# A change to a kernel

A Trainium2 kernel in raw Bass. Each change is traced through the code before it is run; then its result is given, and at the end why.

## The kernel

This version passes the check below. Parts that the changes do not touch are left out, as marked.

~~~python
import numpy as np
import concourse.bass as bass
from concourse import mybir
from contextlib import ExitStack
def gnn_stack(nc, x, adj, adj_t, w_qkv, w_proj, b_proj, gamma, beta_ln, w_q, w_k, w_v_t,
              w_gat, a_gat, beta_gat, w_out, b_out, out):
    f32 = mybir.dt.float32
    f32r = mybir.dt.float32r
    bf16 = mybir.dt.bfloat16
    ALU = mybir.AluOpType
    ACT = mybir.ActivationFunctionType
    AX = mybir.AxisListType
    B, N, D = x.shape
    H = 8
    HD = D // H
    C = D // 128
    PAIRS = B // 2
    RG = 128 // HD
    HC = H // RG
    W33 = HD + 1
    SCALE = float(HD) ** -0.5
    EPS = 1e-5
    MASKED = -1e30
    STREAMS = 6
    x_pairs = x.rearrange("(t b) n d -> t n b d", b=2)
    out_pairs = out.rearrange("(t b) n d -> t n b d", b=2)
    ctx = ExitStack()
    with ctx:
        def sb(name, shape, dt=f32):
            return ctx.enter_context(nc.sbuf_tensor(name, shape, dt))
        def sem(name):
            return ctx.enter_context(nc.semaphore(name))
        def parts(name, shape):
            return [sb(f"{name}_{part}", shape, f32r) for part in ("hi", "lo")]
        adj_sb = sb("adj_sb", [128, N])
        adj_t_sb = sb("adj_t_sb", [128, N])
        w_qkv_sb = sb("w_qkv_sb", [128, C, 3 * D])
# ... lines 38 to 49 left out
        w_qk_p = parts("w_qk", [128, C, D])
        a_gat_bc = sb("a_gat_bc", [128, 2, D])
        b_proj_bc = sb("b_proj_bc", [128, D])
        gamma_bc = sb("gamma_bc", [128, D])
# ... lines 54 to 72 left out
        NORMS = 5
        LN_O = 4
# ... lines 75 to 80 left out
        h_t = [parts(f"h_t{k}", [128, C, 2 * N]) for k in range(3)]
        h_t1_full = sb("h_t1_full", [128, C, 2 * N])
# ... lines 83 to 85 left out
        BC = 2 * HC
# ... lines 87 to 97 left out
        rel = sb("rel", [128, 2, N])
        rel_sq = sb("rel_sq", [128, 2, N])
        sum_sq = sb("sum_sq", [128, 2])
        inv_norm = sb("inv_norm", [128, 2])
        hw = sb("hw", [128, 2, D])
        s_prod = sb("s_prod", [128, 2, 2, D])
        s_sb = sb("s_sb", [128, 2, 2])
        e_sum = sb("e_sum", [128, 2, N])
        e_leaky = sb("e_leaky", [128, 2, N])
        e_mask = sb("e_mask", [128, 2, N])
        e_neg_max = sb("e_neg_max", [128, 2])
        att = sb("att", [128, 2, N])
        att_sum = sb("att_sum", [128, 2])
# ... lines 111 to 117 left out
        mid = ctx.enter_context(nc.psum_tensor("mid", [128, BC, 512], f32))
        bank4 = ctx.enter_context(nc.psum_tensor("bank4", [128, 512], f32))
        bank5 = ctx.enter_context(nc.psum_tensor("bank5", [128, 512], f32))
        bank6 = ctx.enter_context(nc.psum_tensor("bank6", [128, 512], f32))
        bank7 = ctx.enter_context(nc.psum_tensor("bank7", [128, 512], f32))
# ... lines 123 to 135 left out
        h_hi_ready = [sem(f"h_hi_ready{k}") for k in range(3)]
        h_lo_ready = [sem(f"h_lo_ready{k}") for k in range(3)]
        xb_ready, h1_full_ready = sem("xb_ready"), sem("h1_full_ready")
        q_psum, k_psum, v0_psum = sem("q_psum"), sem("k_psum"), sem("v0_psum")
        q_ready, k_ready, v0_ready = sem("q_ready"), [sem(f"k_ready{i}") for i in range(2)], sem("v0_ready")
# ... lines 141 to 145 left out
        o_res_ready, o_gam_ready, x1_ready = sem("o_res_ready"), sem("o_gam_ready"), sem("x1_ready")
        g_psum, g_ready, v1_psum, v1_ready = sem("g_psum"), sem("g_ready"), sem("v1_psum"), sem("v1_ready")
        rel_psum, rel_ready, rel_sq_ready = sem("rel_psum"), sem("rel_ready"), sem("rel_sq_ready")
        sum_sq_psum, sum_sq_ready, inv_norm_ready = sem("sum_sq_psum"), sem("sum_sq_ready"), sem("inv_norm_ready")
        rel_v_psum, x2_ready = sem("rel_v_psum"), sem("x2_ready")
        hw_psum, hw_ready, s_ready = sem("hw_psum"), sem("hw_ready"), sem("s_ready")
        s2_psum, e_sum_ready, e_leaky_ready, e_mask_ready, e_max_ready = (
            sem("s2_psum"), sem("e_sum_ready"), sem("e_leaky_ready"), sem("e_mask_ready"), sem("e_max_ready"))
        att_ready, att_inv_ready, att_norm_ready, att_t_psum, att_t_ready = (
            sem("att_ready"), sem("att_inv_ready"), sem("att_norm_ready"), sem("att_t_psum"), sem("att_t_ready"))
        u_psum, u_exp_ready, x2_exp_ready, x3_ready, x3b_ready = (
            sem("u_psum"), sem("u_exp_ready"), sem("x2_exp_ready"), sem("x3_ready"), sem("x3b_ready"))
        shift3_ready, h3_ready, y_t_psum, y_hi_ready, y_lo_ready, y_psum, x4_ready = (
            sem("shift3_ready"), sem("h3_ready"), sem("y_t_psum"), sem("y_hi_ready"), sem("y_lo_ready"),
            sem("y_psum"), sem("x4_ready"))
        block = ctx.enter_context(nc.Block())
        def done(p, n=1):
            return (p + 1) * n
        def wait_before(eng, s, p, n=1):
            if not isinstance(p, int) or p > 0:
                eng.wait_ge(s, p * n)
        def streams(t):
            return [0 <= t - s < PAIRS for s in range(STREAMS)]
        def run(eng, step):
            for t in range(STREAMS):
                step(t, t % 2, streams(t))
            with eng.Fori(STREAMS, PAIRS - 1, 2) as t:
                step(t, 0, [True] * STREAMS)
                step(t + 1, 1, [True] * STREAMS)
            for t in range(PAIRS, PAIRS + STREAMS - 1):
                step(t, t % 2, streams(t))
        def both(row):
            return row[:].unsqueeze(1).to_broadcast([128, 2, row.shape[-1]])
        CONSTS = [
            (adj_sb, adj),
            (w_q_sb, w_q.rearrange("(c p) n -> p c n", p=128)),
            (w_k_sb, w_k.rearrange("(c p) n -> p c n", p=128)),
            (w_qkv_sb, w_qkv.rearrange("(c p) n -> p c n", p=128)),
            (adj_t_sb, adj_t),
            (w_proj_sb, w_proj.rearrange("(c p) n -> p c n", p=128)),
            (w_v_sb, w_v_t.rearrange("(c p) n -> p c n", p=128)),
# ... lines 187 to 191 left out
            (b_out_bc, b_out.partition_broadcast(128)),
            (a_gat_bc, a_gat.partition_broadcast(128)),
            (beta_gat_bc, beta_gat.partition_broadcast(128)),
        ]
        ALL_CONSTS = 16 * len(CONSTS)
        SPLIT = [(w_qkv_sb, w_qkv_p), (w_proj_sb, w_proj_p), (w_v_sb, w_v_p), (w_gat_sb, w_gat_p),
                 (w_out_sb, w_out_p), (w_qk_sb, w_qk_p)]
        def keys_apart(eng, p, half):
            eng.wait_ge(k_psum, done(p))
            for r in range(half * RG // 2, (half + 1) * RG // 2):
                at = slice(r * HD, (r + 1) * HD)
                dst, src = k_diag[at, :, r, :], bank6[at, :].rearrange("p (h n) -> p h n", h=HC)
                last = eng.tensor_copy(dst, src) if half else eng.activation(dst, src, ACT.Copy)
            last.then_inc(k_ready[half], 1)
        @block.sync
        def _(sp):
            for i in range(2):
                sp.dma_start(x0[:, i], x_pairs[i]).then_inc(x_in[i], 16)
            for dst, src in CONSTS:
                sp.dma_start(dst[:], src).then_inc(const_in, 16)
            def step(t, par, load, store):
                p1, p5 = t - 1, t - 5
                peeled = isinstance(t, int)
                if load:
                    sp.wait_ge(z_ready[0], done(p1))
                    sp.wait_ge(xb_ready, done(p1))
                    sp.dma_start(x0[:, 1 - par], x_pairs[p1 + 2] if peeled else x_pairs[bass.ds(p1 + 2, 1)][0])\
                      .then_inc(x_in[1 - par], 16)
                if store:
                    sp.wait_ge(x4_ready, done(p5))
                    sp.dma_start(out_pairs[p5] if peeled else out_pairs[bass.ds(p5, 1)][0],
                                 x4[:, 1 - par]).then_inc(x_out[1 - par], 16)
            for t in range(STREAMS):
# ... lines 225 to 230 left out
            for i in range(2):
                sp.wait_ge(x_out[i], 16 * (PAIRS // 2))
        @block.tensor
        def _(pe):
            def product(dst, lhs_t, rhs, pick_l, pick_r):
                terms = [(c, a, b) for c in range(C) for a, b in ((0, 0), (0, 1), (1, 0))]
                for n, (c, a, b) in enumerate(terms):
                    last = pe.matmul(dst, pick_l(lhs_t[a], c), pick_r(rhs[b], c),
                                     start=n == 0, stop=n == len(terms) - 1)
                return last
            def transposes(dst, src, k):
                for b in range(2):
                    for c in range(C):
                        last = pe.transpose(dst[:, (c * 2 + b) * N:(c * 2 + b + 1) * N],
                                            src[:, b, c * 128:(c + 1) * 128], ident[:])
                last.then_inc(h_t_psum[k], 1)
            def rows(dst, h, w, w0, signal):
                for b in range(2):
                    last = product(dst[:, b * D:(b + 1) * D], h, w,
                                   lambda a, c: a[:, c, b * N:(b + 1) * N], lambda a, c: a[:, c, w0:w0 + D])
                last.then_inc(signal, 1)
            def columns(dst, w, w0, h, signal):
                for j in range(C):
                    last = product(dst[:, j * 2 * N:(j + 1) * 2 * N], w, h,
                                   lambda a, c: a[:, c, w0 + j * 128:w0 + (j + 1) * 128], lambda a, c: a[:, c])
                last.then_inc(signal, 1)
# ... lines 257 to 266 left out
            def step(t, par, on):
# ... lines 268 to 271 left out
                def transpose_probs(s):
                    pe.wait_ge(probs_ready, done(p2, BC) - (BC - 1 - s))
                    for r in range(RG):
                        last = pe.transpose(mid[:, s, r * N:(r + 1) * N], probs[:, s, r], ident[:])
                    last.then_inc(probs_t_psum, 1)
                def scores(b):
                    for hc in range(HC):
                        s = b * HC + hc
                        pe.matmul(mid[:, s], ident_b[:], mask_b[:].unsqueeze(1).to_broadcast([128, RG, N]),
                                  start=True, stop=False)
                        last = pe.matmul(mid[:, s], q_t[:, par, hc, b * N:(b + 1) * N],
                                         k_diag[:, hc, :, b * N:(b + 1) * N], start=False, stop=True)
                    last.then_inc(scores_psum, 1)
                def heads_times_values(b):
                    pe.wait_ge(probs_t_ready, done(p2, BC) - HC * (1 - b))
                    for h in range(H):
                        last = pe.matmul(mid[:, b, h * W33:(h + 1) * W33], probs_t[:, b * HC + h // RG, h % RG],
                                         v0[:, par, b, h], start=True, stop=True)
                    last.then_inc(heads_psum, 1)
# ... lines 291 to 296 left out
                if front:
                    pe.wait_ge(h_hi_ready[0], done(p1))
                    pe.wait_ge(h_lo_ready[0], done(p1))
                    if on_before[3]:
                        wait_before(pe, x2_ready, p3, 2)
                    elif on_before[1]:
                        wait_before(pe, k_ready[0], p1)
                        wait_before(pe, k_ready[1], p1)
                    columns(bank6, w_qkv_p, 0, h_t[0], q_psum)
                if relation:
# ... lines 307 to 311 left out
                    last.then_inc(o_psum, 1)
                if front:
                    pe.wait_ge(q_ready, done(p1))
                    rows(bank6, h_t[0], w_qkv_p, 2 * D, v0_psum)
                if gat:
                    pe.wait_ge(z_ready[2], done(p4))
                    wait_before(pe, x3_ready, p4)
                    transposes(bank4, z[2], 2)
                if middle:
                    wait_before(pe, o_lo_ready, p2)
                    wait_before(pe, o_ready, p2)
                    scores(1)
                if middle:
                    transpose_probs(0)
                if last_layer:
                    pe.wait_ge(h3_ready, done(p5))
                    if on_before[0]:
                        pe.wait_ge(h_lo_ready[0], done(p1))
                    elif on_before[3]:
                        wait_before(pe, v1_ready, p3)
                    else:
                        wait_before(pe, x4_ready, p5)
                    for c in range(C):
                        for b in range(2):
                            last = pe.matmul(bank7[:, (c * 2 + b) * N:(c * 2 + b + 1) * N],
                                             h3[:, b, c * 128:(c + 1) * 128], adj_t_sb[:], start=True, stop=True)
                    last.then_inc(y_t_psum, 1)
                if middle:
                    transpose_probs(1)
                if gat:
                    pe.wait_ge(h_hi_ready[2], done(p4))
                    pe.wait_ge(h_lo_ready[2], done(p4))
                    rows(bank4, h_t[2], w_gat_p, 0, hw_psum)
                if front:
                    pe.wait_ge(v0_ready, done(p1))
                    columns(bank6, w_qkv_p, D, h_t[0], k_psum)
                if relation:
                    pe.wait_ge(z_ready[1], done(p3))
                    wait_before(pe, sum_sq_ready, p3)
                    transposes(bank5, z[1], 1)
                if last_layer:
                    pe.wait_ge(y_hi_ready, done(p5))
                    pe.wait_ge(y_lo_ready, done(p5))
                    rows(bank7, y_t, w_out_p, 0, y_psum)
                if middle:
                    transpose_probs(2)
                if gat:
                    pe.wait_ge(s_ready, done(p4, 4))
                    pe.wait_ge(hw_ready, done(p4))
                    for b in range(2):
                        last = pe.transpose(bank4[:, 256 + b * N:256 + (b + 1) * N],
                                            s_sb[:, b, 1:2].to_broadcast([128, 128]), ident[:])
                    last.then_inc(s2_psum, 1)
                if middle:
                    transpose_probs(3)
                if relation:
                    pe.wait_ge(h_hi_ready[1], done(p3))
                    pe.wait_ge(h_lo_ready[1], done(p3))
                    columns(bank5, w_qk_p, 0, h_t[1], g_psum)
                if relation:
                    if last_layer:
                        pe.wait_ge(x4_ready, done(p5))
                    elif entry or on_before[0]:
                        pe.wait_ge(h_lo_ready[0], done(p1))
                    rows(bank7, h_t[1], w_v_p, 0, v1_psum)
                if relation:
                    pe.wait_ge(g_ready, done(p3))
                    for b in range(2):
                        for c in range(C):
                            last = pe.matmul(bank5[:, b * N:(b + 1) * N], h_t1_full[:, c, b * N:(b + 1) * N],
                                             g_t[:, c, b * N:(b + 1) * N], start=c == 0, stop=c == C - 1)
                    last.then_inc(rel_psum, 1)
                if middle:
                    heads_times_values(0)
                if gat:
                    pe.wait_ge(att_norm_ready, done(p4, 2))
                    for b in range(2):
                        last = pe.transpose(bank4[:, b * N:(b + 1) * N], att_norm[:, b], ident[:])
                    last.then_inc(att_t_psum, 1)
                if relation:
                    if front:
                        pe.wait_ge(k_ready[0], done(p1))
                        pe.wait_ge(k_ready[1], done(p1))
                    elif on_before[3]:
                        wait_before(pe, x2_ready, p3, 2)
                    pe.wait_ge(v1_ready, done(p3))
                    pe.wait_ge(rel_ready, done(p3))
                    for b in range(2):
                        last = pe.matmul(bank6[:, b * D:(b + 1) * D], rel[:, b], v1[:, b], start=True, stop=True)
                    last.then_inc(rel_v_psum, 1)
                if gat:
                    pe.wait_ge(att_t_ready, done(p4))
                    for b in range(2):
                        last = pe.matmul(bank4[:, b * D:(b + 1) * D], att_t[:, b], hw[:, b], start=True, stop=True)
                    last.then_inc(u_psum, 1)
                if relation:
                    pe.wait_ge(rel_sq_ready, done(p3))
                    for b in range(2):
                        last = pe.matmul(bank5[:, 256 + b:257 + b], rel_sq[:, b], ones[:], start=True, stop=True)
                    last.then_inc(sum_sq_psum, 1)
                if middle:
                    heads_times_values(1)
                if entry:
                    pe.wait_ge(z_ready[0], done(p0))
                    if relation:
                        pe.wait_ge(v1_ready, done(p3))
                    elif on_before[0]:
                        wait_before(pe, h_lo_ready[0], p0)
                    transposes(bank7, z[0], 0)
                if middle:
                    for b in range(2):
                        pe.wait_ge(o_heads_ready, done(p2, 2) - (1 - b))
                        for c in range(C):
                            last = pe.transpose(mid[:, 2, (b * C + c) * N:(b * C + c + 1) * N],
                                                o_heads[:, b, c * 128:(c + 1) * 128], ident[:])
                    last.then_inc(o_t_psum, 1)
            run(pe, step)
        @block.scalar
        def _(act):
            act.wait_ge(const_in, ALL_CONSTS)
            for w, (hi, _) in SPLIT[:-1]:
                act.activation(hi[:], w[:], ACT.Copy).then_inc(w_hi_ready, 1)
            act.wait_ge(folded, 1)
            act.activation(w_qk_sb[:], bank4[:], ACT.Copy).then_inc(folded_ready, 1)
            act.activation(w_qk_p[0][:], bank4[:], ACT.Copy).then_inc(w_hi_ready, 1)
            def step(t, par, on):
                p0, p1, p2, p3, p4, p5 = [t - s for s in range(STREAMS)]
                entry, front, middle, relation, gat, last_layer = on
                def relu_hi(k, p, bank, users):
                    act.wait_ge(h_t_psum[k], done(p))
                    for psum in users:
                        wait_before(act, psum, p)
                    act.activation(h_t[k][0][:], bank[:], ACT.Relu).then_inc(h_hi_ready[k], 1)
                def exps(s):
                    if s % 2 == 0:
                        act.wait_ge(max_ready, done(p2, 2) - (1 - s // 2))
                    wait_before(act, probs_t_psum, p2, BC)
                    for r in range(RG):
                        last = act.activation(probs[:, s, r], mid[:, s, r * N:(r + 1) * N], ACT.Exp,
                                              bias=neg_max[:, s, r:r + 1])
                    last.then_inc(probs_ready, 1)
                def copy_probs_t(s):
                    act.wait_ge(probs_t_psum, done(p2, BC) - (BC - 1 - s))
                    wait_before(act, heads_psum, p2, 2)
                    act.activation(probs_t[:, s], mid[:, s], ACT.Copy).then_inc(probs_t_ready, 1)
                if front:
                    act.wait_ge(q_psum, done(p1))
                    act.activation(q_t[:, 1 - par], bank6[:], ACT.Copy, scale=SCALE).then_inc(q_ready, 1)
                if middle:
                    exps(0)
                if gat:
                    relu_hi(2, p4, bank4, [hw_psum])
                if last_layer:
                    act.wait_ge(shift3_ready, done(p5))
                    wait_before(act, y_t_psum, p5)
                    for b in range(2):
                        last = act.activation(h3[:, b], x3_up[:, 1 - par, b], ACT.Relu, bias=shift3[:, b:b + 1],
                                              scale=rstd[:, 3, b:b + 1])
                    last.then_inc(h3_ready, 1)
                if front:
                    act.wait_ge(v0_psum, done(p1))
                    act.activation(v0[:, 1 - par, :, :, 0:HD], bank6[:].rearrange("p (b h d) -> p b h d", b=2, h=H),
                                   ACT.Copy).then_inc(v0_ready, 1)
                if middle:
                    exps(1)
                if last_layer:
                    act.wait_ge(y_t_psum, done(p5))
                    wait_before(act, y_psum, p5)
                    act.activation(y_t[0][:], bank7[:], ACT.Copy).then_inc(y_hi_ready, 1)
                if middle:
                    copy_probs_t(0)
                if middle:
                    copy_probs_t(1)
                if gat:
                    act.wait_ge(hw_psum, done(p4))
                    act.activation(hw[:], bank4[:], ACT.Copy).then_inc(hw_ready, 1)
                if middle:
                    exps(2)
                if relation:
                    relu_hi(1, p3, bank5, [v1_psum])
                    wait_before(act, rel_psum, p3)
                    act.activation(h_t1_full[:], bank5[:], ACT.Relu).then_inc(h1_full_ready, 1)
                if middle:
                    exps(3)
                if gat:
                    act.wait_ge(s2_psum, done(p4))
                    for b in range(2):
                        act.activation(e_sum[:, b], bank4[:, 256 + b * N:256 + (b + 1) * N], ACT.Identity,
                                       bias=s_sb[:, b, 0:1]).then_inc(e_sum_ready, 1)
                if middle:
                    copy_probs_t(2)
                if middle:
                    copy_probs_t(3)
                if relation:
                    act.wait_ge(g_psum, done(p3))
                    act.activation(g_t[:], bank5[:], ACT.Copy).then_inc(g_ready, 1)
                if front:
                    keys_apart(act, p1, 0)
                if relation:
                    act.wait_ge(v1_psum, done(p3))
                    act.activation(v1[:], bank7[:], ACT.Copy).then_inc(v1_ready, 1)
                if gat:
                    act.wait_ge(e_max_ready, done(p4))
                    wait_before(act, att_norm_ready, p4, 2)
                    for b in range(2):
                        act.activation(att[:, b], e_mask[:, b], ACT.Exp, bias=e_neg_max[:, b:b + 1],
                                       accum_out=att_sum[:, b:b + 1]).then_inc(att_ready, 1)
                if gat:
                    act.wait_ge(att_t_psum, done(p4))
                    act.activation(att_t[:], bank4[:, 0:2 * N], ACT.Copy).then_inc(att_t_ready, 1)
                if gat:
                    act.wait_ge(u_psum, done(p4))
                    wait_before(act, x2_exp_ready, p4)
                    act.activation(u_exp[:].rearrange("p b d -> p (b d)"), bank4[:], ACT.Exp).then_inc(u_exp_ready, 1)
                if entry:
                    relu_hi(0, p0, bank7, [k_psum])
                if middle:
                    act.wait_ge(o_t_psum, done(p2))
                    act.activation(o_t[0][:], mid[:, 2], ACT.Copy).then_inc(o_hi_ready, 1)
            run(act, step)
        @block.vector
        def _(dve):
            dve.wait_ge(const_in, ALL_CONSTS)
            dve.tensor_scalar(mask_b[:], adj_sb[:], 0.0, MASKED, ALU.is_equal, ALU.mult).then_inc(mask_made, 1)
            dve.wait_ge(ident_made, 2)
            dve.tensor_scalar(beta_ident[:], ident[:], beta_gat_bc[:], None, ALU.mult).then_inc(gat_consts_made, 1)
            dve.tensor_scalar(b_out_less[:], b_out_bc[:], -1.0, None, ALU.add).then_inc(gat_consts_made, 1)
            dve.wait_ge(gat_consts_made, 2)
            for n, (w, (hi, lo)) in enumerate(SPLIT):
                dve.wait_ge(w_hi_ready, n + 1)
                if w is w_qk_sb:
                    dve.wait_ge(folded_ready, 1)
                dve.tensor_tensor(lo[:], w[:], hi[:].bitcast(f32), ALU.subtract).then_inc(w_lo_ready, 1)
            def moments(k, p, src):
                wait_before(dve, ln_rstd[k], p)
                for b in range(2):
                    dve.bn_stats(stats[:, k, b], src[:, b]).then_inc(ln_stats[k], 1)
                dve.wait_ge(ln_stats[k], done(p, 2))
                dve.memset(turn[:], 0.0)
                for b in range(2):
                    dve.bn_aggr(mean_var[:, k, b], stats[:, k, b]).then_inc(ln_moments[k], 1)
            def normalize(k, p, dst, src, signal):
                dve.wait_ge(ln_rstd[k], done(p))
                for b in range(2):
                    last = dve.tensor_scalar(dst[:, b], src[:, b], mean_var[:, k, b, 0:1], rstd[:, k, b:b + 1],
                                             ALU.subtract, ALU.mult)
                last.then_inc(signal, 1)
            def relu_lo(k, p, bank):
                dve.wait_ge(h_hi_ready[k], done(p))
                dve.scalar_tensor_tensor(h_t[k][1][:].rearrange("p c n -> p (c n)"), bank[:], 0.0,
                                         h_t[k][0][:].rearrange("p c n -> p (c n)").bitcast(f32),
                                         ALU.max, ALU.subtract).then_inc(h_lo_ready[k], 1)
            def step(t, par, on):
                p0, p1, p2, p3, p4, p5 = [t - s for s in range(STREAMS)]
                entry, front, middle, relation, gat, last_layer = on
                def maxima(half):
                    dve.wait_ge(scores_psum, done(p2, 2) - (1 - half))
                    if half == 0:
                        wait_before(dve, probs_ready, p2, BC)
                    at = slice(2 * half, 2 * half + 2)
                    dve.tensor_reduce(neg_max[:, at], mid[:, at].rearrange("p s (r m) -> p s r m", m=N),
                                      op=ALU.max, axis=AX.X, negate=True).then_inc(max_ready, 1)
                def divide_heads(b):
                    heads = mid[:, b, 0:H * W33].rearrange("p (h d) -> p h d", h=H)
                    dve.wait_ge(heads_psum, done(p2, 2) - (1 - b))
                    dve.reciprocal(inv_sum[:, b], heads[:, :, HD]).then_inc(inv_sum_ready, 1)
                    dve.wait_ge(inv_sum_ready, done(p2, 2) - (1 - b))
                    wait_before(dve, o_t_psum, p2)
                    dve.tensor_tensor(o_heads[:, b].rearrange("p (h d) -> p h d", h=H), heads[:, :, 0:HD],
                                      inv_sum[:, b].unsqueeze(2).to_broadcast([128, H, HD]), ALU.mult)\
                       .then_inc(o_heads_ready, 1)
                if middle:
                    maxima(0)
                if gat:
                    wait_before(dve, h_t_psum[2], p4)
                    normalize(2, p4, z[2], x2[:, par], z_ready[2])
                if relation:
                    dve.wait_ge(o_psum, done(p3))
                    wait_before(dve, o_res_ready, p3)
                    dve.tensor_tensor(o[:], mid[:, 3].rearrange("p (b d) -> p b d", b=2), both(b_proj_bc), ALU.add)\
                       .then_inc(o_ready, 1)
                if last_layer:
                    dve.wait_ge(ln_rstd[3], done(p5))
                    wait_before(dve, h3_ready, p5)
                    dve.scalar_tensor_tensor(shift3[:], mean_var[:, 3, :, 0], -1.0, rstd[:, 3], ALU.mult, ALU.mult)\
                       .then_inc(shift3_ready, 1)
                if relation:
                    dve.wait_ge(o_ready, done(p3))
                    moments(LN_O, p3, o)
                if relation:
                    dve.wait_ge(ln_moments[LN_O], done(p3, 2))
                    for b in range(2):
                        last = dve.scalar_tensor_tensor(o_gam[:, b], o[:, b], mean_var[:, LN_O, b, 0:1], gamma_bc[:],
                                                        ALU.subtract, ALU.mult)
                    last.then_inc(o_gam_ready, 1)
                if gat:
                    relu_lo(2, p4, bank4)
                if relation:
                    dve.wait_ge(o_gam_ready, done(p3))
                    dve.wait_ge(ln_rstd[LN_O], done(p3))
                    dve.wait_ge(o_res_ready, done(p3))
                    for b in range(2):
                        dve.scalar_tensor_tensor(x1[:, 1 - par, b], o_gam[:, b], rstd[:, LN_O, b:b + 1], o_res[:, b],
                                                 ALU.mult, ALU.add).then_inc(x1_ready, 1)
                if relation:
                    dve.wait_ge(x1_ready, done(p3, 2))
                    moments(1, p3, x1[:, 1 - par])
                if middle:
                    maxima(1)
                if relation:
                    wait_before(dve, h_t_psum[1], p3)
                    normalize(1, p3, z[1], x1[:, 1 - par], z_ready[1])
                if last_layer:
                    dve.wait_ge(y_hi_ready, done(p5))
                    dve.tensor_tensor(y_t[1][:].rearrange("p c n -> p (c n)"), bank7[:],
                                      y_t[0][:].rearrange("p c n -> p (c n)").bitcast(f32), ALU.subtract)\
                       .then_inc(y_lo_ready, 1)
                if gat:
                    dve.wait_ge(hw_ready, done(p4))
                    wait_before(dve, s2_psum, p4)
                    for b in range(2):
                        for j in range(2):
                            dve.tensor_tensor_reduce(out=s_prod[:, b, j], in0=hw[:, b], in1=a_gat_bc[:, j],
                                                     scale=1.0, scalar=0.0, op0=ALU.mult, op1=ALU.add,
                                                     accum_out=s_sb[:, b, j:j + 1]).then_inc(s_ready, 1)
                if last_layer:
                    dve.wait_ge(y_psum, done(p5))
                    dve.wait_ge(x3b_ready, done(p5))
                    if not isinstance(t, int) or p5 > 1:
                        dve.wait_ge(x_out[1 - par], 8 * (p5 - (1 - par)))
                    dve.tensor_tensor(x4[:, 1 - par], bank7[:].rearrange("p (b d) -> p b d", b=2), x3b[:], ALU.add)\
                       .then_inc(x4_ready, 1)
                if entry:
                    dve.wait_ge(x_in[par], 8 * (p0 - par + 2))
                    moments(0, p0, x0[:, par])
                if gat:
                    dve.wait_ge(e_sum_ready, done(p4, 2))
                    dve.scalar_tensor_tensor(e_leaky[:], e_sum[:], 0.2, e_sum[:], ALU.mult, ALU.max)\
                       .then_inc(e_leaky_ready, 1)
                if entry:
                    wait_before(dve, h_t_psum[0], p0)
                    normalize(0, p0, z[0], x0[:, par], z_ready[0])
                if gat:
                    dve.wait_ge(e_mask_ready, done(p4))
                    wait_before(dve, att_ready, p4, 2)
                    dve.tensor_reduce(e_neg_max[:], e_mask[:], op=ALU.max, axis=AX.X, negate=True)\
                       .then_inc(e_max_ready, 1)
                if front:
                    keys_apart(dve, p1, 1)
                if gat:
                    dve.wait_ge(att_ready, done(p4, 2))
                    dve.reciprocal(att_inv[:], att_sum[:]).then_inc(att_inv_ready, 1)
                    dve.wait_ge(att_inv_ready, done(p4))
                    wait_before(dve, att_t_psum, p4)
                    for b in range(2):
                        dve.scalar_tensor_tensor(att_norm[:, b], att[:, b], att_inv[:, b:b + 1], beta_ident[:],
                                                 ALU.mult, ALU.add).then_inc(att_norm_ready, 1)
                if relation:
                    dve.wait_ge(rel_psum, done(p3))
                    wait_before(dve, rel_v_psum, p3)
                    dve.tensor_tensor(rel[:], bank5[:, 0:2 * N].rearrange("p (b n) -> p b n", b=2),
                                      both(adj_sb), ALU.mult).then_inc(rel_ready, 1)
                if middle:
                    divide_heads(0)
                if relation:
                    dve.wait_ge(sum_sq_psum, done(p3))
                    dve.tensor_copy(sum_sq[:], bank5[:, 256:258]).then_inc(sum_sq_ready, 1)
                if gat:
                    dve.wait_ge(u_exp_ready, done(p4))
                    dve.scalar_tensor_tensor(x2_exp[:], u_exp[:], 1.0, x2[:, par], ALU.min, ALU.add)\
                       .then_inc(x2_exp_ready, 1)
                    dve.wait_ge(x2_exp_ready, done(p4))
                    dve.scalar_tensor_tensor(x3_up[:, par], bank4[:].rearrange("p (b d) -> p b d", b=2), 0.0, x2_exp[:],
                                             ALU.max, ALU.add).then_inc(x3_ready, 1)
                if middle:
                    divide_heads(1)
                if relation:
                    dve.wait_ge(rel_v_psum, done(p3))
                    dve.wait_ge(inv_norm_ready, done(p3))
                    for b in range(2):
                        dve.scalar_tensor_tensor(x2[:, 1 - par, b], bank6[:, b * D:(b + 1) * D], inv_norm[:, b:b + 1],
                                                 x1[:, 1 - par, b], ALU.mult, ALU.add).then_inc(x2_ready, 1)
                if entry:
                    relu_lo(0, p0, bank7)
                if middle:
                    dve.wait_ge(o_hi_ready, done(p2))
                    wait_before(dve, o_psum, p2)
                    dve.tensor_tensor(o_t[1][:].rearrange("p b c n -> p (b c n)"), mid[:, 2],
                                      o_t[0][:].rearrange("p b c n -> p (b c n)").bitcast(f32), ALU.subtract)\
                       .then_inc(o_lo_ready, 1)
                if gat:
                    dve.wait_ge(x3_ready, done(p4))
                    moments(3, p4, x3_up[:, par])
                if relation:
                    dve.wait_ge(x2_ready, done(p3, 2))
                    moments(2, p3, x2[:, 1 - par])
            run(dve, step)
        @block.gpsimd
        def _(pool):
# ... lines 711 to 724 left out
            def inverse_root(k, p, moments_done):
                pool.wait_ge(ln_moments[k], moments_done)
                pool.tensor_tensor(var_eps[:, k], mean_var[:, k, :, 1], eps[:], ALU.add).then_inc(ln_eps[k], 1)
                pool.wait_ge(ln_eps[k], done(p))
                pool.tensor_tensor(rstd[:, k], var_eps[:, k], minus_half[:], ALU.pow).then_inc(ln_rstd[k], 1)
            def step(t, par, on):
                p0, p1, p2, p3, p4, p5 = [t - s for s in range(STREAMS)]
                entry, front, middle, relation, gat, last_layer = on
                if relation:
                    wait_before(pool, x1_ready, p3, 2)
                    pool.wait_ge(o_ready, done(p3))
                    pool.wait_ge(xb_ready, done(p3))
                    pool.tensor_tensor(o_res[:], o[:], xb[:, 1 - par], ALU.add).then_inc(o_res_ready, 1)
                if relation:
                    inverse_root(LN_O, p3, done(p3, 2))
                if front:
                    pool.wait_ge(x_in[1 - par], 8 * (p1 - (1 - par) + 2))
                    if relation:
                        pool.wait_ge(o_res_ready, done(p3))
                    pool.tensor_tensor(xb[:, 1 - par], x0[:, 1 - par], both(beta_ln_bc), ALU.add).then_inc(xb_ready, 1)
                if relation:
                    wait_before(pool, z_ready[1], p3)
                    inverse_root(1, p3, done(p3, 2))
                if last_layer:
                    pool.wait_ge(x3_ready, done(p5))
                    wait_before(pool, x4_ready, p5)
                    pool.tensor_tensor(x3b[:], x3_up[:, 1 - par], both(b_out_less), ALU.add).then_inc(x3b_ready, 1)
                if relation:
                    pool.wait_ge(h1_full_ready, done(p3))
                    wait_before(pool, v1_psum, p3)
                    pool.tensor_tensor(h_t[1][1][:], h_t1_full[:], h_t[1][0][:].bitcast(f32), ALU.subtract)\
                        .then_inc(h_lo_ready[1], 1)
                if entry:
                    wait_before(pool, z_ready[0], p0)
                    inverse_root(0, p0, done(p0, 2))
                if gat:
                    pool.wait_ge(e_leaky_ready, done(p4))
                    pool.tensor_tensor(e_mask[:], e_leaky[:], both(adj_sb), ALU.mult).then_inc(e_mask_ready, 1)
                if relation:
                    pool.wait_ge(rel_ready, done(p3))
                    wait_before(pool, sum_sq_psum, p3)
                    pool.tensor_tensor(rel_sq[:], rel[:], rel[:], ALU.mult).then_inc(rel_sq_ready, 1)
                    pool.wait_ge(sum_sq_ready, done(p3))
                    wait_before(pool, x2_ready, p3, 2)
                    pool.tensor_tensor(inv_norm[:], sum_sq[:], minus_half[:], ALU.pow).then_inc(inv_norm_ready, 1)
                if gat:
                    wait_before(pool, h3_ready, p4)
                    inverse_root(3, p4, done(p4, 2))
                if relation:
                    wait_before(pool, z_ready[2], p3)
                    inverse_root(2, p3, done(p3, 2))
            run(pool, step)
def kernel(**inputs):
    import concourse.bacc as bacc
    from concourse.bass_utils import run_bass_kernel_spmd
    def laid(a):
        return np.ascontiguousarray(np.asarray(a))
# ... lines 782 to 800 left out
    args = [nc.dram_tensor(f"in_{k}", a.shape, mybir.dt.from_np(a.dtype), kind="ExternalInput").ap()
            for k, a in arrays.items()]
    out = nc.dram_tensor("out_x", arrays["x"].shape, mybir.dt.float32, kind="ExternalOutput").ap()
# ... lines 804 to 810 left out
~~~

## The check

Each version is built for the chip and then run in the instruction-level simulator with its race detector on. The run must end, and the outputs must be finite and agree with the reference within bounds. A version can fail by a data race, a semaphore race, a deadlock, NaN or inf, wrong values, a read of memory that it has not written, or a refusal by the build. The simulator fills memory that was never written with NaN and refuses most reads of bytes that still belong to an earlier tile.

## Change 1, to the kernel above

~~~diff
--- before.py
+++ after.py
@@ -22,6 +22,8 @@
     EPS = 1e-5
     MASKED = -1e30
     STREAMS = 6
+    STEPS = 4
+    FIRST = STREAMS + (PAIRS - STREAMS) % STEPS
     x_pairs = x.rearrange("(t b) n d -> t n b d", b=2)
     out_pairs = out.rearrange("(t b) n d -> t n b d", b=2)
     ctx = ExitStack()
@@ -167,11 +169,11 @@
         def streams(t):
             return [0 <= t - s < PAIRS for s in range(STREAMS)]
         def run(eng, step):
-            for t in range(STREAMS):
+            for t in range(FIRST):
                 step(t, t % 2, streams(t))
-            with eng.Fori(STREAMS, PAIRS - 1, 2) as t:
-                step(t, 0, [True] * STREAMS)
-                step(t + 1, 1, [True] * STREAMS)
+            with eng.Fori(FIRST, PAIRS - STEPS + 1, STEPS) as t:
+                for i in range(STEPS):
+                    step(t + i if i else t, i % 2, [True] * STREAMS)
             for t in range(PAIRS, PAIRS + STREAMS - 1):
                 step(t, t % 2, streams(t))
         def both(row):
@@ -355,6 +357,8 @@
                     rows(bank7, y_t, w_out_p, 0, y_psum)
                 if middle:
                     transpose_probs(2)
+                if middle:
+                    transpose_probs(3)
                 if gat:
                     pe.wait_ge(s_ready, done(p4, 4))
                     pe.wait_ge(hw_ready, done(p4))
@@ -362,11 +366,10 @@
                         last = pe.transpose(bank4[:, 256 + b * N:256 + (b + 1) * N],
                                             s_sb[:, b, 1:2].to_broadcast([128, 128]), ident[:])
                     last.then_inc(s2_psum, 1)
-                if middle:
-                    transpose_probs(3)
                 if relation:
                     pe.wait_ge(h_hi_ready[1], done(p3))
                     pe.wait_ge(h_lo_ready[1], done(p3))
+                    pe.wait_ge(h1_full_ready, done(p3))
                     columns(bank5, w_qk_p, 0, h_t[1], g_psum)
                 if relation:
                     if last_layer:
@@ -404,13 +407,13 @@
                     for b in range(2):
                         last = pe.matmul(bank4[:, b * D:(b + 1) * D], att_t[:, b], hw[:, b], start=True, stop=True)
                     last.then_inc(u_psum, 1)
+                if middle:
+                    heads_times_values(1)
                 if relation:
                     pe.wait_ge(rel_sq_ready, done(p3))
                     for b in range(2):
                         last = pe.matmul(bank5[:, 256 + b:257 + b], rel_sq[:, b], ones[:], start=True, stop=True)
                     last.then_inc(sum_sq_psum, 1)
-                if middle:
-                    heads_times_values(1)
                 if entry:
                     pe.wait_ge(z_ready[0], done(p0))
                     if relation:
@@ -489,10 +492,12 @@
                     exps(2)
                 if relation:
                     relu_hi(1, p3, bank5, [v1_psum])
+                if middle:
+                    exps(3)
+                if relation:
+                    act.wait_ge(h_lo_ready[1], done(p3))
                     wait_before(act, rel_psum, p3)
                     act.activation(h_t1_full[:], bank5[:], ACT.Relu).then_inc(h1_full_ready, 1)
-                if middle:
-                    exps(3)
                 if gat:
                     act.wait_ge(s2_psum, done(p4))
                     for b in range(2):
@@ -505,17 +510,17 @@
                 if relation:
                     act.wait_ge(g_psum, done(p3))
                     act.activation(g_t[:], bank5[:], ACT.Copy).then_inc(g_ready, 1)
+                if gat:
+                    act.wait_ge(e_max_ready, done(p4))
+                    wait_before(act, att_norm_ready, p4, 2)
+                    for b in range(2):
+                        act.activation(att[:, b], e_mask[:, b], ACT.Exp, bias=e_neg_max[:, b:b + 1],
+                                       accum_out=att_sum[:, b:b + 1]).then_inc(att_ready, 1)
                 if front:
                     keys_apart(act, p1, 0)
                 if relation:
                     act.wait_ge(v1_psum, done(p3))
                     act.activation(v1[:], bank7[:], ACT.Copy).then_inc(v1_ready, 1)
-                if gat:
-                    act.wait_ge(e_max_ready, done(p4))
-                    wait_before(act, att_norm_ready, p4, 2)
-                    for b in range(2):
-                        act.activation(att[:, b], e_mask[:, b], ACT.Exp, bias=e_neg_max[:, b:b + 1],
-                                       accum_out=att_sum[:, b:b + 1]).then_inc(att_ready, 1)
                 if gat:
                     act.wait_ge(att_t_psum, done(p4))
                     act.activation(att_t[:], bank4[:, 0:2 * N], ACT.Copy).then_inc(att_t_ready, 1)
@@ -571,6 +576,11 @@
                     at = slice(2 * half, 2 * half + 2)
                     dve.tensor_reduce(neg_max[:, at], mid[:, at].rearrange("p s (r m) -> p s r m", m=N),
                                       op=ALU.max, axis=AX.X, negate=True).then_inc(max_ready, 1)
+                def projections_on_a(b):
+                    for j in range(2):
+                        dve.tensor_tensor_reduce(out=s_prod[:, b, j], in0=hw[:, b], in1=a_gat_bc[:, j],
+                                                 scale=1.0, scalar=0.0, op0=ALU.mult, op1=ALU.add,
+                                                 accum_out=s_sb[:, b, j:j + 1]).then_inc(s_ready, 1)
                 def divide_heads(b):
                     heads = mid[:, b, 0:H * W33].rearrange("p (h d) -> p h d", h=H)
                     dve.wait_ge(heads_psum, done(p2, 2) - (1 - b))
@@ -629,11 +639,12 @@
                 if gat:
                     dve.wait_ge(hw_ready, done(p4))
                     wait_before(dve, s2_psum, p4)
-                    for b in range(2):
-                        for j in range(2):
-                            dve.tensor_tensor_reduce(out=s_prod[:, b, j], in0=hw[:, b], in1=a_gat_bc[:, j],
-                                                     scale=1.0, scalar=0.0, op0=ALU.mult, op1=ALU.add,
-                                                     accum_out=s_sb[:, b, j:j + 1]).then_inc(s_ready, 1)
+                    projections_on_a(0)
+                if relation:
+                    wait_before(dve, v1_psum, p3)
+                    relu_lo(1, p3, bank5)
+                if gat:
+                    projections_on_a(1)
                 if last_layer:
                     dve.wait_ge(y_psum, done(p5))
                     dve.wait_ge(x3b_ready, done(p5))
@@ -658,6 +669,11 @@
                        .then_inc(e_max_ready, 1)
                 if front:
                     keys_apart(dve, p1, 1)
+                if relation:
+                    dve.wait_ge(rel_psum, done(p3))
+                    wait_before(dve, rel_v_psum, p3)
+                    dve.tensor_tensor(rel[:], bank5[:, 0:2 * N].rearrange("p (b n) -> p b n", b=2),
+                                      both(adj_sb), ALU.mult).then_inc(rel_ready, 1)
                 if gat:
                     dve.wait_ge(att_ready, done(p4, 2))
                     dve.reciprocal(att_inv[:], att_sum[:]).then_inc(att_inv_ready, 1)
@@ -666,16 +682,8 @@
                     for b in range(2):
                         dve.scalar_tensor_tensor(att_norm[:, b], att[:, b], att_inv[:, b:b + 1], beta_ident[:],
                                                  ALU.mult, ALU.add).then_inc(att_norm_ready, 1)
-                if relation:
-                    dve.wait_ge(rel_psum, done(p3))
-                    wait_before(dve, rel_v_psum, p3)
-                    dve.tensor_tensor(rel[:], bank5[:, 0:2 * N].rearrange("p (b n) -> p b n", b=2),
-                                      both(adj_sb), ALU.mult).then_inc(rel_ready, 1)
                 if middle:
                     divide_heads(0)
-                if relation:
-                    dve.wait_ge(sum_sq_psum, done(p3))
-                    dve.tensor_copy(sum_sq[:], bank5[:, 256:258]).then_inc(sum_sq_ready, 1)
                 if gat:
                     dve.wait_ge(u_exp_ready, done(p4))
                     dve.scalar_tensor_tensor(x2_exp[:], u_exp[:], 1.0, x2[:, par], ALU.min, ALU.add)\
@@ -686,13 +694,16 @@
                 if middle:
                     divide_heads(1)
                 if relation:
+                    dve.wait_ge(sum_sq_psum, done(p3))
+                    dve.tensor_copy(sum_sq[:], bank5[:, 256:258]).then_inc(sum_sq_ready, 1)
+                if entry:
+                    relu_lo(0, p0, bank7)
+                if relation:
                     dve.wait_ge(rel_v_psum, done(p3))
                     dve.wait_ge(inv_norm_ready, done(p3))
                     for b in range(2):
                         dve.scalar_tensor_tensor(x2[:, 1 - par, b], bank6[:, b * D:(b + 1) * D], inv_norm[:, b:b + 1],
                                                  x1[:, 1 - par, b], ALU.mult, ALU.add).then_inc(x2_ready, 1)
-                if entry:
-                    relu_lo(0, p0, bank7)
                 if middle:
                     dve.wait_ge(o_hi_ready, done(p2))
                     wait_before(dve, o_psum, p2)
@@ -749,11 +760,6 @@
                     pool.wait_ge(x3_ready, done(p5))
                     wait_before(pool, x4_ready, p5)
                     pool.tensor_tensor(x3b[:], x3_up[:, 1 - par], both(b_out_less), ALU.add).then_inc(x3b_ready, 1)
-                if relation:
-                    pool.wait_ge(h1_full_ready, done(p3))
-                    wait_before(pool, v1_psum, p3)
-                    pool.tensor_tensor(h_t[1][1][:], h_t1_full[:], h_t[1][0][:].bitcast(f32), ALU.subtract)\
-                        .then_inc(h_lo_ready[1], 1)
                 if entry:
                     wait_before(pool, z_ready[0], p0)
                     inverse_root(0, p0, done(p0, 2))
~~~

### Trace

1. Hunks in order.
- `STEPS`, `FIRST`: loop constants.
- `run`: peeled range, loop bounds and unrolling for the engines that call it.
- PE: `transpose_probs(3)` (bank `mid[:,3]`) goes ahead of the s2 transposes. `h1_full_ready` wait added before the g columns (bank5).
- PE: `heads_times_values(1)` (`mid[:,1]`) goes ahead of the sum_sq matmul (bank5).
- ACT: `exps(3)` goes before the `h_t1_full` activation, which gains a wait on `h_lo_ready[1]`.
- ACT: `att` exps go ahead of `keys_apart` and `v1`.
- DVE: helper `projections_on_a`; new `relu_lo(1, p3, bank5)` between its two calls.
- DVE: `rel` goes ahead of the att reciprocal; the `sum_sq` copy goes after `divide_heads(1)`; `relu_lo(0)` goes before `x2`.
- Pool: the subtraction that made `h_t[1][1]` is removed.

2. Does the loop cover each t once, with the right parity? PAIRS is not printed. The passing loop and `16 * (PAIRS // 2)` go with an even PAIRS, so (PAIRS-6)%4 is 0 or 2 and FIRST is 6 or 8, both even. With PAIRS=64 as an example: 58%4=2, FIRST=8, peeled t=0..7, loop starts 8,12,...,60 (end 61 exclusive), covering 8..63, then the tail 64..68. `i % 2` equals t%2 because FIRST and STEPS are even. A PAIRS of 6 or 8 would give an empty loop; the size is left out, so that remains a small doubt.

3. Are peeled t=6 and 7 right? `streams(6)` is all True. On DVE, `p5 > 1` skips the x_out wait at t=6 (p5=1, x4 slot 1, first use) and at t=7 waits for 8*(2-0)=16, the first store of slot 0. Those are the proper values. `on_before` is defined in left-out lines 268 to 271. SP has its own loop, partly left out, and it does not call the altered lines in what is printed; counts by pair are unaffected.

4. PE `transpose_probs(3)`: it waits `probs_ready` at done(p2,4)-0, that is, the fourth group, from `exps(3)`. At ACT that group needs `max_ready`, the previous step's `probs_t_psum`, and the earlier `relu_hi(1)`, whose `h_t_psum[1]` comes from PE's `transposes(bank5, z[1], 1)` above it. None needs s2, so no cycle. `mid[:,3]` is overwritten only after `exps(3)` has read it: the same semaphore orders that.

5. New `relu_lo(1)`. Operands: bank5 [128,512] is the one PSUM tensor input; `h_t[1][0]` in SBUF viewed as [128, C*2N], with C=2 and N=128 as implied by bank4 and transposes filling 512 columns. It is the form already used for k=0 and 2, with one PSUM input and an SBUF output in f32r, and no two SBUF tensor inputs in different quadrants. Values: max(bank5,0) minus hi, which equals the removed `h_t1_full` minus hi.
- RAW on hi: `dve.wait_ge(h_hi_ready[k], done(p))`.
- WAR on lo: its readers are g columns and v1 rows; `wait_before(dve, v1_psum, p3)` covers both, v1 being later on PE.
- Count: one increment per pair, now from DVE only. Pool's increment is gone, so done(p3) is met by one source.

6. Does ACT collide with DVE on bank5? The Trainium skill's PSUM page says that any two of TensorE, ScalarE and VectorE on one bank and quadrant at once raise an error, reads included. ACT reads bank5 in `relu_hi(1)`; its completion raises `h_hi_ready[1]`, and DVE starts then. ACT meanwhile runs `exps(3)` on `mid[:,3]`. Its second bank5 read stands behind `act.wait_ge(h_lo_ready[1], done(p3))`. PE then overwrites bank5 in g columns after h_hi, h_lo and `h1_full_ready`. The last wait is essential, as `h_lo_ready` no longer implies that `h_t1_full` has been read out; it is present. It also orders the later rel matmul's read of `h_t1_full`.

7. Can that circle hang? ACT waits for DVE's relu_lo(1). DVE needs before it `hw_ready` (ACT emits hw before `exps(2)`), previous `s2_psum`, `y_lo` after `y_hi` (ACT earlier), and `z_ready[1]`. DVE `maxima(1)` needs scores(1), early on PE. All lie before ACT's wait. `projections_on_a(1)` follows, s_ready reaches 4 per pair, PE sends s2, ACT makes e_sum. Closed without a cycle.

8. Projections split: `s_sb` is rewritten after `s2_psum` prior; ACT's bias read of `s_sb[:, b, 0:1]` was covered when DVE waited `e_sum_ready` in the prior step. hw is unchanged between the two calls, since ACT rewrites it only after the next hw_psum.

9. ACT `att` earlier: it needs `e_max_ready`. DVE reaches it through x4, moments(0), e_leaky (e_sum, ACT earlier), z0 (Pool rstd), e_mask (Pool). None needs this step's keys or v1. Pool before e_mask no longer waits `h1_full_ready`, and its remaining waits are on o, xb, x3 and moments. `e_mask` reuse: e_leaky of the next pair follows e_sum, after the prior att on ACT, whose completion DVE also waited through `att_ready`. Closed.

10. DVE `rel` earlier: it needs `rel_psum`, hence `g_ready` (ACT before att) and v1 rows, which wait `x4_ready` (DVE earlier) or `h_lo_ready[0]`. No att dependency on PE before rel. Overwriting rel waits `rel_v_psum`; the Pool reader of the previous rel finished before the previous sum_sq matmul, which DVE awaited by `sum_sq_psum`. PE's sum_sq write to bank5 waits `rel_sq_ready`, which Pool raises after `rel_ready`, so bank5 is free.

11. v1 now after att and keys: PE's rel_v waits `k_ready` and `v1_ready`, and it sits behind the att transposes, which need DVE att_norm after rel. ACT's keys and v1 need only k_psum and v1_psum, both earlier on PE. It flows. Bank7's next writer, `transposes(bank7, z[0], 0)`, waits `v1_ready`.

12. Tail of DVE: PE now issues u, heads(1), sum_sq, z0 transposes, o_t. DVE takes divide_heads(0), u_exp/x3, divide_heads(1), sum_sq, relu_lo(0), x2. relu_lo(0) needs `h_hi_ready[0]`: ACT relu_hi(0) after u_exp, with bank7 transposes; neither needs x2. o_t needs both o_heads, already issued. x2 needs `inv_norm_ready`, Pool after sum_sq. `heads_times_values(1)` writes `mid[:,1]`, whose reader copy_probs_t(1) is awaited through `probs_t_ready` at all four. Next z[1] transposes into bank5 wait `sum_sq_ready`; next bank6 use waits `x2_ready` or follows rel_v by the printed waits. Closed.

13. Prologue and tail: the relation stream starts at t=3 with p3=0, where `wait_before` skips v1_psum; without relation, gat simply calls both projections in succession. No unmatched wait appears.

14. Weighing: no fault is found. The riskiest new access is DVE's bank5 read beside ACT's second read, closed by `act.wait_ge(h_lo_ready[1], done(p3))` and PE's `pe.wait_ge(h1_full_ready, done(p3))`. The remaining doubt is the unseen PAIRS and left-out step lines. The forecast is a pass.

Verdict before the run: it passes the check (chance of passing: 88 in 100).

### Result

The version passed the check.

## Why change 1 passed

A near version failed with a data race:

~~~text
PsumBankConflict: PSUM bank conflict (core 0): DVE READ(bank5) and the earlier Activation READ(bank5) both use PSUM bank 5, partitions 0-31, and nothing orders them: the earlier instruction is Activation instruction #57 and engine DVE is only synchronized with Activation instructions through #56.
Prior Instruction I-2029 : ACT Activation out=[dt.float32@h_t1_full_set:[[512, 128], [1, 512]]] in=[dt.float32@bank5_set:[[512, 128], [1, 512]], 0, 1, 0] func=ActivationFunctionType.Relu  update:S[h1_full_ready]++1
[cut]
~~~

From that version to this one (the hunks that bear on the fault; 7 others are left out):

~~~diff
--- before.py
+++ after.py
@@ -484,15 +486,17 @@
                 if middle:
                     copy_probs_t(1)
-                if middle:
-                    exps(2)
                 if gat:
                     act.wait_ge(hw_psum, done(p4))
                     act.activation(hw[:], bank4[:], ACT.Copy).then_inc(hw_ready, 1)
+                if middle:
+                    exps(2)
                 if relation:
                     relu_hi(1, p3, bank5, [v1_psum])
+                if middle:
+                    exps(3)
+                if relation:
+                    act.wait_ge(h_lo_ready[1], done(p3))
                     wait_before(act, rel_psum, p3)
                     act.activation(h_t1_full[:], bank5[:], ACT.Relu).then_inc(h1_full_ready, 1)
-                if middle:
-                    exps(3)
                 if gat:
                     act.wait_ge(s2_psum, done(p4))
@@ -631,12 +640,10 @@
                     dve.wait_ge(hw_ready, done(p4))
                     wait_before(dve, s2_psum, p4)
-                    for b in range(2):
-                        for j in range(2):
-                            dve.tensor_tensor_reduce(out=s_prod[:, b, j], in0=hw[:, b], in1=a_gat_bc[:, j],
-                                                     scale=1.0, scalar=0.0, op0=ALU.mult, op1=ALU.add,
-                                                     accum_out=s_sb[:, b, j:j + 1]).then_inc(s_ready, 1)
+                    projections_on_a(0)
                 if relation:
                     wait_before(dve, v1_psum, p3)
                     relu_lo(1, p3, bank5)
+                if gat:
+                    projections_on_a(1)
                 if last_layer:
                     dve.wait_ge(y_psum, done(p5))
~~~

The riskiest place is bank5 once DVE runs `relu_lo(1, p3, bank5)`. That call waits only for `h_hi_ready[1]`, which ACT raises with the `relu_hi` read. ACT then has a second read of the same bank, the one that fills `h_t1_full`. The rule comes from the PSUM page and the message alike: two engines on one bank and quadrant must be ordered, even when both only read.

The near version already had the DVE call, but its `h_t1_full` activation followed `relu_hi(1, ...)` with no wait for DVE. Its message names exactly that pair: DVE READ(bank5) against the ACT Relu that updates `h1_full_ready`. DVE was synchronized through Activation #56, likely the `relu_hi` read, while the second read was #57.

This version adds `act.wait_ge(h_lo_ready[1], done(p3))` before the second read, so the order is ACT, DVE, ACT. `exps(3)` on `mid[:, 3]` fills the gap. On PE, `pe.wait_ge(h1_full_ready, done(p3))` keeps the g columns from overwriting bank5 too early; no printed hunk between the two versions touches that line. There is no cycle, because `relu_lo(1)` needs nothing that ACT issues after its wait.

In the kernel before the change, Pool made the low part from SBUF after `h1_full_ready`, so DVE had no read of bank5 there. The simulator pass does not settle the chip (not run).

The trace in hindsight. Step 6 decided it: it asked whether ACT and DVE collide on bank5 and closed the question with the line the near version lacks. Step 7 rightly showed that the new wait makes no cycle.

Step 9 is false where it says of Pool before `e_mask` that "its remaining waits are on o, xb, x3 and moments". Pool also waits there on `x_in`, `x1_ready`, `x4_ready`, `z_ready`, its own `ln_eps` and `e_leaky_ready`. The conclusion of no cycle stands.

Step 2's "PAIRS is not printed" holds only for its value: `PAIRS = B // 2` is printed, but the size of `x` is not. Step 3 left `on_before` open, its line being left out. The pass settles both for the checked size only.

To carry over. When a subtraction moves from an engine reading SBUF to one reading a PSUM bank, check every other engine's reads of that bank, including a second read issued after the one whose semaphore is awaited.
